# A change to a kernel

A Trainium2 kernel in raw Bass. Each change is traced through the code before it is run; then its result is given, and at the end why.

## The inputs

From the reference program:

~~~python
kernel_name = 'mk_xattn_seq_d1_seqx_r8_237627'
_drawn_inputs = setup_inputs
def setup_inputs(seed: int=0):
    np.random.seed(seed)
    _w = jnp.asarray
    def _rec_inputs():
        import jax
        import jax.numpy as jnp
        _rk = jax.random.key(seed)
        x = -0.0002928 + 1 * jax.random.normal(jax.random.fold_in(_rk, 1), (64, 64, 256), jnp.float32)
        _lenS = 64 - jax.random.randint(jax.random.fold_in(_rk, 7), (64,), 0, max(1, 64 // 4) + 1, jnp.int32)
        _lenS2 = 64 - jax.random.randint(jax.random.fold_in(_rk, 8), (64,), 0, max(1, 64 // 4) + 1, jnp.int32)
        _ctx_2048P = jax.random.normal(jax.random.fold_in(_rk, 11), (64, 16, 256), jnp.float32)
        _ctx_2048c = jax.random.dirichlet(jax.random.fold_in(_rk, 511), 0.3 * jnp.ones((16,), jnp.float32), (64, 64))
        _ctx_2048t = jnp.einsum('bsk,bkd->bsd', _ctx_2048c, _ctx_2048P)
        _ctx_2048t = _ctx_2048t * jax.lax.rsqrt(jnp.mean(jnp.square(_ctx_2048t)) + 1e-12) * 0.953939
        ctx_2048 = -1.39393e-06 + 0.999914 * (_ctx_2048t + 0.3 * jax.random.normal(jax.random.fold_in(_rk, 611), (64, 64, 256), jnp.float32))
        return (x, ctx_2048)
    x, ctx_2048 = _rec_inputs()
    def _L0_xattn_setup():
        import jax, jax.numpy as jnp
        import numpy as np
        N, C, S, S2, H, CTX = (4, 64, 256, 256, 8, 64)
        EPS = 1e-05
        key = jax.random.key(seed)
        ks = jax.random.split(key, 6)
        sd = lambda fan: 1.0 / np.sqrt(fan)
        return {'input': jax.random.normal(ks[0], (N, C, S), jnp.float32), 'context': jax.random.normal(ks[1], (N, CTX, S2), jnp.float32), 'gamma': jnp.ones((C,), jnp.float32), 'beta': jnp.zeros((C,), jnp.float32), 'Wq': jax.random.normal(ks[2], (C * H, C), jnp.float32) * sd(C), 'bq': jnp.zeros((C * H,), jnp.float32), 'Wkv': jax.random.normal(ks[3], (C * H * 2, CTX), jnp.float32) * sd(CTX), 'bkv': jnp.zeros((C * H * 2,), jnp.float32), 'Wo': jax.random.normal(ks[4], (C, C * H), jnp.float32) * sd(C * H), 'bo': jnp.zeros((C,), jnp.float32)}
    _L0_xattn_all = _L0_xattn_setup()
    _L0_xattn_in = {k: v for k, v in _L0_xattn_all.items() if k in ('gamma', 'beta', 'Wq', 'bq', 'Wkv', 'bkv', 'Wo', 'bo')}
    del _L0_xattn_all
    return {'x': x, 'ctx_2048': ctx_2048, 'L0_xattn_gamma': _L0_xattn_in['gamma'], 'L0_xattn_beta': _L0_xattn_in['beta'], 'L0_xattn_Wq': _L0_xattn_in['Wq'], 'L0_xattn_bq': _L0_xattn_in['bq'], 'L0_xattn_Wkv': _L0_xattn_in['Wkv'], 'L0_xattn_bkv': _L0_xattn_in['bkv'], 'L0_xattn_Wo': _L0_xattn_in['Wo'], 'L0_xattn_bo': _L0_xattn_in['bo']}
def setup_inputs(seed=0):
    import zlib
    import numpy as np
    out = dict(_drawn_inputs(seed))
    spreads = {'L0_xattn_gamma': (1.0, 0.2),
     'L0_xattn_beta': (0.0, 0.1),
     'L0_xattn_bq': (0.0, 0.1),
     'L0_xattn_bkv': (0.0, 0.1),
     'L0_xattn_bo': (0.0, 0.1)}
    factors = {}
    for name, (base, spread) in spreads.items():
        noise = np.random.default_rng([zlib.crc32(name.encode()), seed]).standard_normal(out[name].shape)
        drawn = base * np.exp(spread * noise) if base else spread * noise
        out[name] = jnp.asarray(drawn.astype(out[name].dtype))
    for name, factor in factors.items():
        out[name] = (out[name] * factor).astype(out[name].dtype)
    return out
~~~

## The kernel

This version passes the check below.

~~~python
from contextlib import ExitStack
import concourse.bass as bass
from concourse import mybir
F32 = mybir.dt.float32
ALU = mybir.AluOpType
ACT = mybir.ActivationFunctionType
AX = mybir.AxisListType
B, C, S = 64, 64, 256
K, CK = 256, 64
H = 8
EPS = 1e-5
SCALE = float(C) ** -0.5
PS = 2
NPAIR = B // PS
UNITS = PS * H
STEPS = UNITS // 2
QT = S // 128
HP = H // 2
KB = K // 32
QB = 4
PAIRS_OF_BANKS = 2
SLOTS = 4
MIXES = 4
def at(kind, *times):
    return [(time, kind, i) for i, time in enumerate(times)]
PE_ORDER = (at('scores', 0.00, 1.12, 3.45, 4.98, 7.20, 10.10, 10.87, 13.52)
            + at('mix', 18.00, 18.76, 20.22, 21.75, 22.51, 23.96, 24.73, 25.42) + at('project_out', 30.21)
            + at('project_in', -4.44, -3.75) + at('mean', -16.22) + at('var', -15.24))
ACT_ORDER = (at('exp', 1.93, 3.39, 5.57, 7.31, 9.13, 12.04, 13.84, 15.63) + at('t', -2.59, -0.79, 1.00, 1.43)
             + at('z', 26.50, 27.24))
DVE_ORDER = (at('weights', -2.64, 0.96) + at('max', 0.98, 2.44, 4.61, 6.36, 8.18, 11.09, 11.92, 14.52)
             + at('recip', 4.28, 6.30, 8.04, 9.87, 10.78, 13.60, 15.35, 18.38)
             + at('turn', 7.19, 9.01, 9.93, 12.75, 13.66, 15.41, 19.42, 21.45) + at('moments', -30.11)
             + at('mean_var', -28.73) + at('spread', -15.74) + at('sample_var', -14.19)
             + at('turn_context', 4.34) + at('result', 32.64))
POOL_ORDER = (at('divide', 5.51, 6.92, 8.33, 10.63, 12.04, 13.80, 15.54, 18.58) + at('root', -12.01)
              + at('norm', -10.47, -6.26))
SYNC_ORDER = (at('load_x', -5.06) + at('load_c', 14.52) + at('load_ct', 5.14) + at('spread_context', 4.94)
              + at('residual', 24.64) + at('store', 33.14))
def in_order(order):
    return sorted(order, key=lambda work: work[0] % UNITS)
class Pair:
    def __init__(self, j, c):
        self.j, self.c = j, c
    def shift(self, n):
        return Pair(self.j, self.c + n)
    def exists(self):
        return not isinstance(self.j, int) or 0 <= self.c < NPAIR
    def first(self):
        return isinstance(self.j, int) and self.c == 0
    def parity(self):
        return self.c % 2
    def count(self, per_pair, k):
        return self.j * (2 * per_pair) + (per_pair * self.c + k)
    def dma_count(self, k):
        return self.j * 16 + 16 * (self.c // 2 + k)
    def rows(self):
        return self.j * (2 * PS) + PS * self.c
def work(pair, order):
    for at, kind, item in in_order(order):
        owner = pair.shift(-int(at // UNITS))
        if owner.exists():
            yield kind, item, owner
def wait(eng, sem, value):
    if not isinstance(value, int) or value > 0:
        eng.wait_ge(sem, value)
def on_both_halves(vector):
    return vector.unsqueeze(0).broadcast_to([2, C])
def walk(eng, steps):
    for c in range(-3, 3):
        steps(Pair(0, c))
    with eng.Fori(0, (NPAIR - 8) // 2) as j:
        steps(Pair(j, 3))
        steps(Pair(j, 4))
    for c in range(NPAIR - 5, NPAIR + 2):
        steps(Pair(0, c))
def build(nc, x, ctx, gamma, beta, Wq, bq, Wkv, bkv, Wo, bo, out):
    stack = ExitStack()
    with stack:
        def sb(name, shape, dt=F32):
            return stack.enter_context(nc.sbuf_tensor(name, shape, dt))
        def pb(name, shape):
            return stack.enter_context(nc.psum_tensor(name, shape, F32))
        def sem(name):
            return stack.enter_context(nc.semaphore(name))
        wq2 = sb("wq2", [128, HP, 2, C])
        wk = sb("wk", [128, HP, CK])
        wv2 = sb("wv2", [128, HP, 2, CK])
        wo = sb("wo", [C, H * C])
        bq_col = sb("bq_col", [128, HP])
        bv_col = sb("bv_col", [128, HP])
        bo2 = sb("bo2", [128, 1])
        gamma2 = sb("gamma2", [128, 1])
        beta_col = sb("beta_col", [C, 1])
        gamma_scaled = sb("gamma_scaled", [128, 1])
        qk = sb("qk", [128, H, CK])
        qk_gamma = sb("qk_gamma", [128, H, CK])
        d_part = sb("d_part", [128, HP])
        d_col = sb("d_col", [128, HP])
        wo_t2 = sb("wo_t2", [128, HP, 2, C])
        u = sb("u", [128, HP, C])
        out_bias = sb("out_bias", [128, 1])
        ident = sb("ident", [128, 128])
        ones = sb("ones", [128, 128])
        minus_half = sb("minus_half", [128, PS])
        x2 = [sb(f"x2_{i}", [128, PS, S]) for i in range(2)]
        c2 = [sb(f"c2_{i}", [128, PS, K]) for i in range(2)]
        x_res = [sb(f"x_res_{i}", [128, S]) for i in range(2)]
        ctx_rows = sb("ctx_rows", [128, PS, 2, K // QB])
        ctx_turned = sb("ctx_turned", [128, KB // QB, PS, C])
        ctx_keys = [sb(f"ctx_keys_{i}", [128, KB, PS, C]) for i in range(2)]
        moments = sb("moments", [128, PS, 6])
        mean_var = sb("mean_var", [128, PS, 2])
        mean = sb("mean", [128, PS])
        centred = sb("centred", [128, PS])
        squared = sb("squared", [128, PS])
        spread = sb("spread", [128, PS])
        variance = sb("variance", [128, PS])
        rstd = sb("rstd", [128, PS])
        xhat = sb("xhat", [128, PS, S])
        t = [sb(f"t_{i}", [128, HP, PS, S]) for i in range(2)]
        neg_max = sb("neg_max", [128, STEPS, 2 * QT])
        denom = sb("denom", [128, STEPS, 2 * QT])
        recip = sb("recip", [128, STEPS, 2 * QT])
        probs = sb("probs", [128, SLOTS, 2 * QT, K])
        probs_t = [sb(f"probs_t_{i}", [128, PS, KB, 2, HP, QT, 32]) for i in range(2)]
        z_sb = sb("z_sb", [128, PS, HP, S])
        y = [sb(f"y_{i}", [128, S]) for i in range(2)]
        fill = [pb(f"fill_{i}", [128, 2, 512]) for i in range(PAIRS_OF_BANKS)]
        z = pb("z", [128, QB, 512])
        qk_loaded = sem("qk_loaded")
        weights_loaded = sem("weights_loaded")
        x_loaded = [sem(f"x_loaded_{i}") for i in range(2)]
        c_loaded = [sem(f"c_loaded_{i}") for i in range(2)]
        ctx_rows_loaded = sem("ctx_rows_loaded")
        ctx_keys_loaded = [sem(f"ctx_keys_loaded_{i}") for i in range(2)]
        x_res_loaded = [sem(f"x_res_loaded_{i}") for i in range(2)]
        y_free = [sem(f"y_free_{i}") for i in range(2)]
        consts_ready = sem("consts_ready")
        w_mm = sem("w_mm")
        w_act = sem("w_act")
        w_dve = sem("w_dve")
        moments_ready = sem("moments_ready")
        mean_var_ready = sem("mean_var_ready")
        mean_summed = sem("mean_summed")
        centred_ready = sem("centred_ready")
        squared_ready = sem("squared_ready")
        spread_ready = sem("spread_ready")
        var_summed = sem("var_summed")
        variance_ready = sem("variance_ready")
        rstd_ready = sem("rstd_ready")
        xhat_ready = sem("xhat_ready")
        ctx_turned_ready = sem("ctx_turned_ready")
        projected = sem("projected")
        t_ready = sem("t_ready")
        scored = sem("scored")
        max_ready = sem("max_ready")
        exp_ready = sem("exp_ready")
        recip_ready = sem("recip_ready")
        probs_ready = sem("probs_ready")
        turned = sem("turned")
        mixed = sem("mixed")
        z_ready = sem("z_ready")
        summed_out = sem("summed_out")
        y_ready = sem("y_ready")
        qk_weights = [(gamma2[:, :], on_both_halves(gamma))] + [
            (wq2[:, :, i, :], Wq.rearrange("(p r) c -> r p c", r=128)) for i in range(2)]
        out_weights = [(wo[:, :], Wo), (bv_col[:, :], bkv[H * C:2 * H * C].rearrange("(p r) -> r p", r=128)),
                       (bo2[:, :], on_both_halves(bo))]
        k_weights = [(wk[:, :, :], Wkv[0:H * C, :].rearrange("(p r) c -> r p c", r=128))]
        v_weights = [(beta_col[:, :], beta.unsqueeze(1)), (bq_col[:, :], bq.rearrange("(p r) -> r p", r=128))] + [
            (wv2[:, :, i, :], Wkv[H * C:2 * H * C, :].rearrange("(p r) c -> r p c", r=128)) for i in range(2)]
        QK_DMAS = len(qk_weights) + len(k_weights)
        OTHER_DMAS = len(out_weights) + len(v_weights)
        def load_weights(eng, weights, loaded):
            for dst, src in weights:
                eng.dma_start(dst, src, allow_slow_non_contiguous=True).then_inc(loaded, 16)
        block = stack.enter_context(nc.Block())
        @block.sync
        def _(sync):
            def load_x(pair, row):
                p = pair.parity()
                src = x[bass.ds(row, PS), :, :].rearrange("s c q -> c s q")
                for half in range(2):
                    sync.dma_start(x2[p][64 * half:64 * half + 64, :, :], src).then_inc(x_loaded[p], 16)
            def load_c(pair, row):
                p = pair.parity()
                src = ctx[bass.ds(row, PS), :, :].rearrange("s c q -> c s q")
                for half in range(2):
                    sync.dma_start(c2[p][64 * half:64 * half + 64, :, :], src).then_inc(c_loaded[p], 16)
            def load_ct(row):
                for g in range(QB):
                    src = ctx[bass.ds(row, PS), :, K // QB * g:K // QB * (g + 1)].rearrange("s (e j) k -> j s e k", j=32)
                    sync.dma_start(ctx_rows[32 * g:32 * g + 32, :, :, :], src).then_inc(ctx_rows_loaded, 16)
            load_x(Pair(0, 0), 0)
            for p in range(2):
                sync.sem_inc(y_free[p], 16)
            load_weights(sync, k_weights, qk_loaded)
            load_c(Pair(0, 0), 0)
            load_weights(sync, v_weights, weights_loaded)
            load_x(Pair(0, 1), 2)
            load_ct(0)
            load_c(Pair(0, 1), 2)
            AHEAD = {"load_x": 2, "load_c": 2, "load_ct": 1}
            def steps(pair):
                rows = {}
                for kind, item, owner in work(pair, SYNC_ORDER):
                    if kind != "spread_context":
                        row = owner.shift(AHEAD.get(kind, 0)).rows()
                        rows[kind] = row if isinstance(row, int) else sync.snap(row)
                for kind, item, owner in work(pair, SYNC_ORDER):
                    p = owner.parity()
                    if kind == "load_x" and owner.shift(2).exists():
                        wait(sync, xhat_ready, owner.count(PS, PS))
                        load_x(owner.shift(2), rows[kind])
                    elif kind == "load_c" and owner.shift(2).exists():
                        wait(sync, scored, owner.count(STEPS, STEPS))
                        load_c(owner.shift(2), rows[kind])
                    elif kind == "load_ct" and owner.shift(1).exists():
                        wait(sync, ctx_turned_ready, owner.count(1, 1))
                        load_ct(rows[kind])
                    elif kind == "spread_context":
                        wait(sync, ctx_turned_ready, owner.count(1, 1))
                        for g in range(QB):
                            for a in range(QB):
                                sync.dma_start(ctx_keys[p][32 * a:32 * a + 32, 2 * g:2 * g + 2, :, :],
                                               ctx_turned[32 * g:32 * g + 32, :, :, :]).then_inc(ctx_keys_loaded[p], 16)
                    elif kind == "residual":
                        if owner.shift(-2).exists():
                            wait(sync, y_ready, owner.shift(-2).count(1, 1))
                        sync.dma_start(x_res[p][:, :], x[bass.ds(rows[kind], PS), :, :].rearrange("s c q -> (s c) q")
                                       ).then_inc(x_res_loaded[p], 16)
                    elif kind == "store":
                        wait(sync, y_ready, owner.count(1, 1))
                        sync.dma_start(out[bass.ds(rows[kind], PS), :, :].rearrange("s c q -> (s c) q"),
                                       y[p][:, :]).then_inc(y_free[p], 16)
            walk(sync, steps)
            for p in range(2):
                sync.wait_ge(y_free[p], 16 * (NPAIR // 2 + 1))
        @block.tensor
        def _(pe):
            def query_key_products():
                pe.wait_ge(qk_loaded, 16 * QK_DMAS)
                for h in range(H):
                    r = 64 * (h % 2)
                    mm = pe.matmul(fill[0][:, h % 2, CK * (h // 2):CK * (h // 2) + CK],
                                   wq2[r:r + 64, h // 2, :, :], wk[r:r + 64, h // 2, :], start=True, stop=True)
                mm.then_inc(w_mm, 1)
                pe.wait_ge(weights_loaded, 16 * OTHER_DMAS)
                for p in range(HP):
                    mm = pe.transpose(fill[1][:, 1, C * p:C * p + C], wo[:, 128 * p:128 * p + 128], ident[0:64, 0:64])
                mm.then_inc(w_mm, 1)
                pe.wait_ge(w_act, 3)
                for p in range(HP):
                    pe.matmul(fill[1][:, 0, p:p + 1], qk[0:64, 2 * p:2 * p + 2, :], beta_col[:, :], start=True, stop=True)
                for p in range(HP):
                    for r in (0, 64):
                        mm = pe.matmul(fill[1][r:r + 64, 0, HP + p:HP + p + 1], wk[r:r + 64, p, :],
                                       bq_col[r:r + 64, p:p + 1], start=True, stop=True)
                mm.then_inc(w_mm, 1)
                pe.wait_ge(w_dve, 1)
            def output_value_products():
                pe.wait_ge(w_act, 5)
                pe.wait_ge(w_dve, 3)
                banks = (fill[1][:, 1, :], fill[0][:, 1, :])
                for h in range(H):
                    r = 64 * (h % 2)
                    mm = pe.matmul(banks[h % 2][:, C * (h // 2):C * (h // 2) + C],
                                   wv2[r:r + 64, h // 2, :, :], wo_t2[r:r + 64, h // 2, 0, :], start=True, stop=True)
                mm.then_inc(w_mm, 1)
                for p in range(HP):
                    mm = pe.matmul(fill[1][:, 0, 0:1], wo_t2[:, p, :, :], bv_col[:, p:p + 1],
                                   start=(p == 0), stop=(p == HP - 1))
                mm.then_inc(w_mm, 1)
            def scores(pair, k):
                s, hp, p = k // HP, k % HP, pair.parity()
                banks = fill[k % PAIRS_OF_BANKS]
                if k == 0:
                    wait(pe, c_loaded[p], pair.dma_count(1) * 2)
                if s == 0:
                    wait(pe, t_ready, pair.count(HP, hp + 1))
                if pair.first() and k == 0:
                    pe.wait_ge(w_act, 7)
                if pair.first() and k == 1:
                    pe.wait_ge(w_dve, 4)
                owner, before = (pair, k - PAIRS_OF_BANKS) if k >= PAIRS_OF_BANKS else (pair.shift(-1), k - PAIRS_OF_BANKS + STEPS)
                if owner.exists():
                    wait(pe, exp_ready, owner.count(UNITS, 2 * before + 2))
                for qt in range(QT):
                    for o in range(2):
                        r = 64 * o
                        mm = pe.matmul(banks[:, o, K * qt:K * qt + K], t[p][r:r + 64, hp, s, 128 * qt:128 * qt + 128],
                                       c2[p][r:r + 64, s, :], start=True, stop=True)
                mm.then_inc(scored, 1)
            def project_in(pair, i):
                if i == 0:
                    wait(pe, xhat_ready, pair.count(PS, PS))
                if pair.shift(-2).exists():
                    wait(pe, z_ready, pair.shift(-2).count(2, i + 1))
                for o in range(2):
                    r = 64 * o
                    hp = 2 * i + o
                    mm = pe.matmul(z[:, hp, :], qk_gamma[r:r + 64, 2 * hp:2 * hp + 2, :], xhat[r:r + 64, :, :],
                                   start=True, stop=True)
                mm.then_inc(projected, 1)
            def mix(pair, i):
                s, p = i // MIXES, pair.parity()
                if i == 0:
                    wait(pe, turned, pair.count(STEPS, HP))
                    wait(pe, ctx_keys_loaded[p], pair.dma_count(1) * (4 * QB))
                    if pair.shift(-1).exists():
                        wait(pe, y_ready, pair.shift(-1).count(1, 1))
                    if pair.shift(1).exists():
                        wait(pe, t_ready, pair.shift(1).count(HP, HP))
                    if pair.shift(2).exists():
                        wait(pe, variance_ready, pair.shift(2).count(1, 1))
                elif i == MIXES:
                    wait(pe, turned, pair.count(STEPS, STEPS))
                for b in range(KB // MIXES * (i % MIXES), KB // MIXES * (i % MIXES + 1)):
                    for g in range(2):
                        for a in range(QB):
                            r = 32 * a
                            mm = pe.matmul(z[64 * g:64 * g + 64, a, S * s:S * s + S], ctx_keys[p][r:r + 32, b, s, :],
                                           probs_t[p][r:r + 32, s, b, g, :, :, :], start=(b == 0), stop=(b == KB - 1))
                if i % MIXES == MIXES - 1:
                    mm.then_inc(mixed, 1)
            def project_out(pair):
                wait(pe, z_ready, pair.count(2, 2))
                if pair.shift(2).exists():
                    wait(pe, t_ready, pair.shift(2).count(HP, 1))
                for hp in range(HP):
                    for s in range(PS):
                        mm = pe.matmul(z[64 * s:64 * s + 64, 0, 0:S], u[:, hp, :], z_sb[:, s, hp, :],
                                       start=(hp == 0), stop=(hp == HP - 1))
                mm.then_inc(summed_out, 1)
            def sum_means(pair):
                wait(pe, mean_var_ready, pair.count(PS, PS))
                if pair.shift(-1).exists():
                    wait(pe, t_ready, pair.shift(-1).count(HP, 2))
                if pair.shift(-1).exists():
                    wait(pe, variance_ready, pair.shift(-1).count(1, 1))
                pe.matmul(z[:, 1, 0:PS], ones[:, :], mean_var[:, :, 0], start=True, stop=True).then_inc(mean_summed, 1)
            def sum_spreads(pair):
                wait(pe, spread_ready, pair.count(1, 1))
                pe.matmul(z[:, 1, PS:2 * PS], ones[:, :], spread[:, :], start=True, stop=True).then_inc(var_summed, 1)
            def steps(pair):
                for kind, item, owner in work(pair, PE_ORDER):
                    if kind == "scores":
                        scores(owner, item)
                    elif kind == "mix":
                        mix(owner, item)
                    elif kind == "project_out":
                        project_out(owner)
                    elif kind == "project_in":
                        if owner.first():
                            if item == 0:
                                query_key_products()
                            else:
                                output_value_products()
                        project_in(owner, item)
                    elif kind == "mean":
                        sum_means(owner)
                    else:
                        sum_spreads(owner)
            pe.wait_ge(consts_ready, 4)
            walk(pe, steps)
        @block.scalar
        def _(act):
            def query_key_steps():
                act.wait_ge(qk_loaded, 16 * QK_DMAS)
                act.mul(gamma_scaled[:, :], gamma2[:, :], SCALE).then_inc(w_act, 1)
                act.wait_ge(w_mm, 1)
                for i in range(2):
                    act.copy(qk[:, i::2, :], fill[0][:, i, 0:HP * CK].rearrange("r (p c) -> r p c", p=HP)
                             ).then_inc(w_act, 1)
                act.wait_ge(w_mm, 2)
                for i in range(2):
                    act.copy(wo_t2[:, :, i, :], fill[1][:, 1, 0:HP * C].rearrange("r (p c) -> r p c", p=HP)
                             ).then_inc(w_act, 1)
                act.wait_ge(w_dve, 3)
            def output_value_steps():
                act.wait_ge(w_mm, 4)
                banks = (fill[1][:, 1, :], fill[0][:, 1, :])
                for i in range(2):
                    r = 64 * i
                    act.copy(u[r:r + 64, :, :], banks[i][r:r + 64, 0:HP * C].rearrange("r (p c) -> r p c", p=HP)
                             ).then_inc(w_act, 1)
            def exponentials(pair, k):
                wait(act, max_ready, pair.count(STEPS, k + 1))
                owner, before = (pair, k - SLOTS) if k >= SLOTS else (pair.shift(-1), k - SLOTS + STEPS)
                if owner.exists():
                    wait(act, turned, owner.count(STEPS, before + 1))
                for o in range(2):
                    bank = fill[k % PAIRS_OF_BANKS][:, o, :]
                    for qt in range(QT):
                        g = QT * o + qt
                        ins = act.activation(probs[:, k % SLOTS, g, :], bank[:, K * qt:K * qt + K], ACT.Exp,
                                             bias=neg_max[:, k, g:g + 1], accum_out=denom[:, k, g:g + 1])
                    ins.then_inc(exp_ready, 1)
            def query_rows(pair, hp):
                if hp % 2 == 0:
                    wait(act, projected, pair.count(HP // 2, hp // 2 + 1))
                if pair.shift(-2).exists():
                    wait(act, scored, pair.shift(-2).count(STEPS, HP + hp + 1))
                act.activation(t[pair.parity()][:, hp, :, :], z[:, hp, :], ACT.Identity,
                               bias=d_col[:, hp:hp + 1]).then_inc(t_ready, 1)
            def copy_z(pair, i):
                wait(act, mixed, pair.count(PS, PS))
                if i == 0 and pair.shift(-1).exists():
                    wait(act, summed_out, pair.shift(-1).count(1, 1))
                act.copy(z_sb[:, :, :, :].rearrange("p s h (t a j) -> p a (s h t) j", t=QT, a=QB)[:, 2 * i:2 * i + 2, :, :],
                         z[:, 2 * i:2 * i + 2, :].rearrange("p a (g j) -> p a g j", j=32)).then_inc(z_ready, 1)
            def steps(pair):
                for kind, item, owner in work(pair, ACT_ORDER):
                    if kind == "t":
                        if owner.first():
                            if item == 0:
                                query_key_steps()
                            elif item == 2:
                                output_value_steps()
                        query_rows(owner, item)
                    elif kind == "exp":
                        exponentials(owner, item)
                    else:
                        copy_z(owner, item)
            load_weights(act, qk_weights, qk_loaded)
            load_weights(act, out_weights, weights_loaded)
            walk(act, steps)
        @block.vector
        def _(dve):
            def query_key_steps():
                dve.wait_ge(w_act, 3)
                dve.tensor_scalar(qk_gamma[:, :, :], qk[:, :, :], gamma_scaled[:, 0:1], None, ALU.mult
                                  ).then_inc(w_dve, 1)
                dve.wait_ge(w_mm, 3)
                dve.tensor_scalar(d_part[:, :], fill[1][:, 0, 0:HP], SCALE, None, ALU.mult).then_inc(w_dve, 1)
                dve.wait_ge(w_dve, 2)
                dve.scalar_tensor_tensor(out=d_col[:, :], in0=fill[1][:, 0, HP:2 * HP], scalar=SCALE, in1=d_part[:, :],
                                         op0=ALU.mult, op1=ALU.add).then_inc(w_dve, 1)
            def output_value_steps():
                dve.wait_ge(w_mm, 5)
                dve.tensor_tensor(out_bias[:, :], fill[1][:, 0, 0:1], bo2[:, :], ALU.add).then_inc(w_dve, 1)
            def row_max(pair, k):
                wait(dve, scored, pair.count(STEPS, k + 1))
                dve.tensor_reduce(neg_max[:, k, :],
                                  fill[k % PAIRS_OF_BANKS][:, :, :].rearrange("p o (t k) -> p (o t) k", t=QT),
                                  AX.X, ALU.max, negate=True).then_inc(max_ready, 1)
            def reciprocal(pair, k):
                wait(dve, exp_ready, pair.count(UNITS, 2 * k + 2))
                dve.reciprocal(recip[:, k, :], denom[:, k, :]).then_inc(recip_ready, 1)
            def turn(pair, k):
                wait(dve, probs_ready, pair.count(STEPS, k + 1))
                s, hp, p = k // HP, k % HP, pair.parity()
                if hp == 0 and pair.shift(-2).exists():
                    wait(dve, mixed, pair.shift(-2).count(PS, s + 1))
                dve.transpose(probs_t[p][:, s, :, :, hp, :, :].rearrange("p b o t j -> p o t b j"),
                              probs[:, k % SLOTS, :, :].rearrange("p (o t) (b j) -> p o t b j", t=QT, j=32)
                              ).then_inc(turned, 1)
            def turn_context(pair):
                wait(dve, ctx_rows_loaded, pair.count(16 * QB, 16 * QB))
                if pair.shift(-1).exists():
                    before = pair.shift(-1)
                    wait(dve, ctx_keys_loaded[before.parity()], before.dma_count(1) * (4 * QB))
                dve.transpose(ctx_turned[:, :, :, :].rearrange("p b s (e j) -> p (s e) b j", j=32),
                              ctx_rows[:, :, :, :].rearrange("p s e (b i) -> p (s e) b i", i=32)).then_inc(ctx_turned_ready, 1)
            def channel_moments(pair):
                p = pair.parity()
                wait(dve, x_loaded[p], pair.dma_count(1) * 2)
                for s in range(PS):
                    dve.bn_stats(moments[:, s, :], x2[p][:, s, :]).then_inc(moments_ready, 1)
            def channel_mean_var(pair):
                for s in range(PS):
                    dve.bn_aggr(mean_var[:, s, :], moments[:, s, :]).then_inc(mean_var_ready, 1)
            def channel_spread(pair):
                wait(dve, mean_summed, pair.count(1, 1))
                if pair.shift(-1).exists():
                    wait(dve, xhat_ready, pair.shift(-1).count(PS, PS))
                dve.tensor_copy(mean[:, :], z[:, 1, 0:PS]).then_inc(centred_ready, 1)
                dve.tensor_tensor(centred[:, :], mean_var[:, :, 0], z[:, 1, 0:PS], ALU.subtract
                                  ).then_inc(centred_ready, 1)
                wait(dve, centred_ready, pair.count(2, 2))
                dve.tensor_tensor(squared[:, :], centred[:, :], centred[:, :], ALU.mult).then_inc(squared_ready, 1)
                wait(dve, squared_ready, pair.count(1, 1))
                dve.tensor_tensor(spread[:, :], squared[:, :], mean_var[:, :, 1], ALU.add).then_inc(spread_ready, 1)
            def sample_variance(pair):
                wait(dve, var_summed, pair.count(1, 1))
                dve.tensor_scalar(variance[:, :], z[:, 1, PS:2 * PS], EPS, None, ALU.add).then_inc(variance_ready, 1)
            def result(pair):
                p = pair.parity()
                wait(dve, summed_out, pair.count(1, 1))
                wait(dve, x_res_loaded[p], pair.dma_count(1))
                wait(dve, y_free[p], pair.dma_count(1))
                dve.scalar_tensor_tensor(out=y[p][:, :], in0=z[:, 0, 0:S], scalar=out_bias[:, 0:1], in1=x_res[p][:, :],
                                         op0=ALU.add, op1=ALU.add).then_inc(y_ready, 1)
            def steps(pair):
                for kind, item, owner in work(pair, DVE_ORDER):
                    if kind == "weights":
                        if owner.first() and item == 0:
                            query_key_steps()
                        elif owner.first():
                            output_value_steps()
                    elif kind == "max":
                        row_max(owner, item)
                    elif kind == "recip":
                        reciprocal(owner, item)
                    elif kind == "turn":
                        turn(owner, item)
                    elif kind == "moments":
                        channel_moments(owner)
                        wait(dve, moments_ready, owner.count(PS, PS))
                    elif kind == "mean_var":
                        channel_mean_var(owner)
                    elif kind == "spread":
                        channel_spread(owner)
                    elif kind == "sample_var":
                        sample_variance(owner)
                    elif kind == "turn_context":
                        turn_context(owner)
                    elif kind == "result":
                        result(owner)
            walk(dve, steps)
        @block.gpsimd
        def _(pool):
            pool.memset(ident[:, :], 0.0).then_inc(consts_ready, 1)
            pool.memset(ones[:, :], 1.0 / 128).then_inc(consts_ready, 1)
            pool.memset(minus_half[:, :], -0.5).then_inc(consts_ready, 1)
            pool.wait_ge(consts_ready, 3)
            pool.affine_select(out=ident[:, :], in_=ident[:, :], compare_op=ALU.not_equal, fill=1.0, base=0,
                               pattern=[[-1, 128]], channel_multiplier=1).then_inc(consts_ready, 1)
            def divide(pair, k):
                wait(pool, recip_ready, pair.count(STEPS, k + 1))
                p = probs[:, k % SLOTS, :, :]
                pool.tensor_tensor(p, p, recip[:, k, :].unsqueeze(2).broadcast_to([128, 2 * QT, K]), ALU.mult
                                   ).then_inc(probs_ready, 1)
            def inverse_root(pair):
                wait(pool, variance_ready, pair.count(1, 1))
                wait(pool, x_loaded[pair.parity()], pair.dma_count(1) * 2)
                if pair.shift(-1).exists():
                    wait(pool, xhat_ready, pair.shift(-1).count(PS, PS))
                    wait(pool, projected, pair.shift(-1).count(HP // 2, HP // 2))
                pool.tensor_tensor(rstd[:, :], variance[:, :], minus_half[:, :], ALU.pow).then_inc(rstd_ready, 1)
            def normalise(pair, s):
                p = pair.parity()
                pool.tensor_scalar(xhat[:, s, :], x2[p][:, s, :], mean[:, s:s + 1], rstd[:, s:s + 1],
                                   ALU.subtract, ALU.mult).then_inc(xhat_ready, 1)
            def steps(pair):
                for kind, item, owner in work(pair, POOL_ORDER):
                    if kind == "divide":
                        divide(owner, item)
                    elif kind == "root":
                        inverse_root(owner)
                        wait(pool, rstd_ready, owner.count(1, 1))
                    else:
                        normalise(owner, item)
            walk(pool, steps)
_INS = ["x", "ctx_2048", "L0_xattn_gamma", "L0_xattn_beta", "L0_xattn_Wq", "L0_xattn_bq", "L0_xattn_Wkv",
        "L0_xattn_bkv", "L0_xattn_Wo", "L0_xattn_bo"]
def kernel(**inputs):
    import numpy as np
    import concourse.bacc as bacc
    from concourse.bass_utils import run_bass_kernel_spmd
    nc = bacc.Bacc("TRN2", target_bir_lowering=False, num_devices=1)
    arrays, args = {}, []
    for name in _INS:
        a = np.ascontiguousarray(inputs[name])
        arrays[f"in_{name}"] = a
        args.append(nc.dram_tensor(f"in_{name}", a.shape, mybir.dt.from_np(a.dtype), kind="ExternalInput").ap())
    args.append(nc.dram_tensor("out", (B, C, S), F32, kind="ExternalOutput").ap())
    build(nc, *args)
    r = run_bass_kernel_spmd(nc, [arrays], core_ids=[0])
    return r.results[0]["out"]
~~~

## The check

Each version is built for the chip and then run in the instruction-level simulator with its race detector on. The run must end, and the outputs must be finite and agree with the reference within bounds. A version can fail by a data race, a semaphore race, a deadlock, NaN or inf, wrong values, a read of memory that it has not written, or a refusal by the build. The simulator fills memory that was never written with NaN and refuses most reads of bytes that still belong to an earlier tile.

## Change 1, to the kernel above

~~~diff
--- before.py
+++ after.py
@@ -21,6 +21,7 @@
 PAIRS_OF_BANKS = 2
 SLOTS = 4
 MIXES = 4
+WARM_UP = 12
 def at(kind, *times):
     return [(time, kind, i) for i, time in enumerate(times)]
 PE_ORDER = (at('scores', 0.00, 1.12, 3.45, 4.98, 7.20, 10.10, 10.87, 13.52)
@@ -28,7 +29,7 @@
             + at('project_in', -4.44, -3.75) + at('mean', -16.22) + at('var', -15.24))
 ACT_ORDER = (at('exp', 1.93, 3.39, 5.57, 7.31, 9.13, 12.04, 13.84, 15.63) + at('t', -2.59, -0.79, 1.00, 1.43)
              + at('z', 26.50, 27.24))
-DVE_ORDER = (at('weights', -2.64, 0.96) + at('max', 0.98, 2.44, 4.61, 6.36, 8.18, 11.09, 11.92, 14.52)
+DVE_ORDER = (at('max', 0.98, 2.44, 4.61, 6.36, 8.18, 11.09, 11.92, 14.52)
              + at('recip', 4.28, 6.30, 8.04, 9.87, 10.78, 13.60, 15.35, 18.38)
              + at('turn', 7.19, 9.01, 9.93, 12.75, 13.66, 15.41, 19.42, 21.45) + at('moments', -30.11)
              + at('mean_var', -28.73) + at('spread', -15.74) + at('sample_var', -14.19)
@@ -165,11 +166,11 @@
         y_ready = sem("y_ready")
         qk_weights = [(gamma2[:, :], on_both_halves(gamma))] + [
             (wq2[:, :, i, :], Wq.rearrange("(p r) c -> r p c", r=128)) for i in range(2)]
+        k_weights = [(wk[:, :, :], Wkv[0:H * C, :].rearrange("(p r) c -> r p c", r=128)),
+                     (beta_col[:, :], beta.unsqueeze(1)), (bq_col[:, :], bq.rearrange("(p r) -> r p", r=128))]
         out_weights = [(wo[:, :], Wo), (bv_col[:, :], bkv[H * C:2 * H * C].rearrange("(p r) -> r p", r=128)),
                        (bo2[:, :], on_both_halves(bo))]
-        k_weights = [(wk[:, :, :], Wkv[0:H * C, :].rearrange("(p r) c -> r p c", r=128))]
-        v_weights = [(beta_col[:, :], beta.unsqueeze(1)), (bq_col[:, :], bq.rearrange("(p r) -> r p", r=128))] + [
-            (wv2[:, :, i, :], Wkv[H * C:2 * H * C, :].rearrange("(p r) c -> r p c", r=128)) for i in range(2)]
+        v_weights = [(wv2[:, :, i, :], Wkv[H * C:2 * H * C, :].rearrange("(p r) c -> r p c", r=128)) for i in range(2)]
         QK_DMAS = len(qk_weights) + len(k_weights)
         OTHER_DMAS = len(out_weights) + len(v_weights)
         def load_weights(eng, weights, loaded):
@@ -197,9 +198,9 @@
                 sync.sem_inc(y_free[p], 16)
             load_weights(sync, k_weights, qk_loaded)
             load_c(Pair(0, 0), 0)
-            load_weights(sync, v_weights, weights_loaded)
             load_x(Pair(0, 1), 2)
             load_ct(0)
+            load_weights(sync, v_weights, weights_loaded)
             load_c(Pair(0, 1), 2)
             AHEAD = {"load_x": 2, "load_c": 2, "load_ct": 1}
             def steps(pair):
@@ -239,6 +240,9 @@
                 sync.wait_ge(y_free[p], 16 * (NPAIR // 2 + 1))
         @block.tensor
         def _(pe):
+            def warm_up():
+                for _ in range(WARM_UP):
+                    pe.matmul(fill[1][:, 1, 0:128], ones[:, :], ones[:, :], start=True, stop=True)
             def query_key_products():
                 pe.wait_ge(qk_loaded, 16 * QK_DMAS)
                 for h in range(H):
@@ -246,10 +250,7 @@
                     mm = pe.matmul(fill[0][:, h % 2, CK * (h // 2):CK * (h // 2) + CK],
                                    wq2[r:r + 64, h // 2, :, :], wk[r:r + 64, h // 2, :], start=True, stop=True)
                 mm.then_inc(w_mm, 1)
-                pe.wait_ge(weights_loaded, 16 * OTHER_DMAS)
-                for p in range(HP):
-                    mm = pe.transpose(fill[1][:, 1, C * p:C * p + C], wo[:, 128 * p:128 * p + 128], ident[0:64, 0:64])
-                mm.then_inc(w_mm, 1)
+            def query_key_biases():
                 pe.wait_ge(w_act, 3)
                 for p in range(HP):
                     pe.matmul(fill[1][:, 0, p:p + 1], qk[0:64, 2 * p:2 * p + 2, :], beta_col[:, :], start=True, stop=True)
@@ -258,18 +259,22 @@
                         mm = pe.matmul(fill[1][r:r + 64, 0, HP + p:HP + p + 1], wk[r:r + 64, p, :],
                                        bq_col[r:r + 64, p:p + 1], start=True, stop=True)
                 mm.then_inc(w_mm, 1)
-                pe.wait_ge(w_dve, 1)
+            def turn_output_weights():
+                pe.wait_ge(weights_loaded, 16 * OTHER_DMAS)
+                pe.wait_ge(consts_ready, 4)
+                pe.wait_ge(t_ready, HP)
+                for p in range(HP):
+                    mm = pe.transpose(z[:, 3, C * p:C * p + C], wo[:, 128 * p:128 * p + 128], ident[0:64, 0:64])
+                mm.then_inc(w_mm, 1)
             def output_value_products():
                 pe.wait_ge(w_act, 5)
-                pe.wait_ge(w_dve, 3)
-                banks = (fill[1][:, 1, :], fill[0][:, 1, :])
                 for h in range(H):
                     r = 64 * (h % 2)
-                    mm = pe.matmul(banks[h % 2][:, C * (h // 2):C * (h // 2) + C],
+                    mm = pe.matmul(z[:, 2 + h % 2, C * (h // 2):C * (h // 2) + C],
                                    wv2[r:r + 64, h // 2, :, :], wo_t2[r:r + 64, h // 2, 0, :], start=True, stop=True)
                 mm.then_inc(w_mm, 1)
                 for p in range(HP):
-                    mm = pe.matmul(fill[1][:, 0, 0:1], wo_t2[:, p, :, :], bv_col[:, p:p + 1],
+                    mm = pe.matmul(z[:, 0, 0:1], wo_t2[:, p, :, :], bv_col[:, p:p + 1],
                                    start=(p == 0), stop=(p == HP - 1))
                 mm.then_inc(w_mm, 1)
             def scores(pair, k):
@@ -279,10 +284,8 @@
                     wait(pe, c_loaded[p], pair.dma_count(1) * 2)
                 if s == 0:
                     wait(pe, t_ready, pair.count(HP, hp + 1))
-                if pair.first() and k == 0:
-                    pe.wait_ge(w_act, 7)
                 if pair.first() and k == 1:
-                    pe.wait_ge(w_dve, 4)
+                    pe.wait_ge(w_dve, 3)
                 owner, before = (pair, k - PAIRS_OF_BANKS) if k >= PAIRS_OF_BANKS else (pair.shift(-1), k - PAIRS_OF_BANKS + STEPS)
                 if owner.exists():
                     wait(pe, exp_ready, owner.count(UNITS, 2 * before + 2))
@@ -346,23 +349,32 @@
             def steps(pair):
                 for kind, item, owner in work(pair, PE_ORDER):
                     if kind == "scores":
+                        if owner.first() and item == 2:
+                            turn_output_weights()
+                        elif owner.first() and item == 4:
+                            output_value_products()
                         scores(owner, item)
                     elif kind == "mix":
                         mix(owner, item)
                     elif kind == "project_out":
                         project_out(owner)
                     elif kind == "project_in":
-                        if owner.first():
-                            if item == 0:
-                                query_key_products()
-                            else:
-                                output_value_products()
+                        if owner.first() and item == 0:
+                            pe.wait_ge(w_dve, 1)
+                        elif owner.shift(-1).first() and item == 0:
+                            pe.wait_ge(w_act, 7)
+                            pe.wait_ge(w_dve, 4)
                         project_in(owner, item)
                     elif kind == "mean":
                         sum_means(owner)
+                        if owner.first():
+                            query_key_products()
                     else:
                         sum_spreads(owner)
-            pe.wait_ge(consts_ready, 4)
+                        if owner.first():
+                            query_key_biases()
+            pe.wait_ge(consts_ready, 2)
+            warm_up()
             walk(pe, steps)
         @block.scalar
         def _(act):
@@ -373,17 +385,16 @@
                 for i in range(2):
                     act.copy(qk[:, i::2, :], fill[0][:, i, 0:HP * CK].rearrange("r (p c) -> r p c", p=HP)
                              ).then_inc(w_act, 1)
-                act.wait_ge(w_mm, 2)
+            def output_weight_steps():
+                act.wait_ge(w_mm, 3)
                 for i in range(2):
-                    act.copy(wo_t2[:, :, i, :], fill[1][:, 1, 0:HP * C].rearrange("r (p c) -> r p c", p=HP)
+                    act.copy(wo_t2[:, :, i, :], z[:, 3, 0:HP * C].rearrange("r (p c) -> r p c", p=HP)
                              ).then_inc(w_act, 1)
-                act.wait_ge(w_dve, 3)
             def output_value_steps():
                 act.wait_ge(w_mm, 4)
-                banks = (fill[1][:, 1, :], fill[0][:, 1, :])
                 for i in range(2):
                     r = 64 * i
-                    act.copy(u[r:r + 64, :, :], banks[i][r:r + 64, 0:HP * C].rearrange("r (p c) -> r p c", p=HP)
+                    act.copy(u[r:r + 64, :, :], z[r:r + 64, 2 + i, 0:HP * C].rearrange("r (p c) -> r p c", p=HP)
                              ).then_inc(w_act, 1)
             def exponentials(pair, k):
                 wait(act, max_ready, pair.count(STEPS, k + 1))
@@ -413,18 +424,20 @@
             def steps(pair):
                 for kind, item, owner in work(pair, ACT_ORDER):
                     if kind == "t":
-                        if owner.first():
-                            if item == 0:
-                                query_key_steps()
-                            elif item == 2:
-                                output_value_steps()
+                        if owner.first() and item == 0:
+                            act.wait_ge(w_dve, 3)
                         query_rows(owner, item)
                     elif kind == "exp":
+                        if owner.first() and item == 2:
+                            output_weight_steps()
+                        elif owner.first() and item == 4:
+                            output_value_steps()
                         exponentials(owner, item)
                     else:
                         copy_z(owner, item)
             load_weights(act, qk_weights, qk_loaded)
             load_weights(act, out_weights, weights_loaded)
+            query_key_steps()
             walk(act, steps)
         @block.vector
         def _(dve):
@@ -432,14 +445,20 @@
                 dve.wait_ge(w_act, 3)
                 dve.tensor_scalar(qk_gamma[:, :, :], qk[:, :, :], gamma_scaled[:, 0:1], None, ALU.mult
                                   ).then_inc(w_dve, 1)
-                dve.wait_ge(w_mm, 3)
+            def query_key_bias_steps():
+                dve.wait_ge(w_mm, 2)
                 dve.tensor_scalar(d_part[:, :], fill[1][:, 0, 0:HP], SCALE, None, ALU.mult).then_inc(w_dve, 1)
                 dve.wait_ge(w_dve, 2)
                 dve.scalar_tensor_tensor(out=d_col[:, :], in0=fill[1][:, 0, HP:2 * HP], scalar=SCALE, in1=d_part[:, :],
                                          op0=ALU.mult, op1=ALU.add).then_inc(w_dve, 1)
+            def first_normalise():
+                dve.wait_ge(rstd_ready, 1)
+                for s in range(PS):
+                    dve.tensor_scalar(xhat[:, s, :], x2[0][:, s, :], mean[:, s:s + 1], rstd[:, s:s + 1],
+                                      ALU.subtract, ALU.mult).then_inc(xhat_ready, 1)
             def output_value_steps():
                 dve.wait_ge(w_mm, 5)
-                dve.tensor_tensor(out_bias[:, :], fill[1][:, 0, 0:1], bo2[:, :], ALU.add).then_inc(w_dve, 1)
+                dve.tensor_tensor(out_bias[:, :], z[:, 0, 0:1], bo2[:, :], ALU.add).then_inc(w_dve, 1)
             def row_max(pair, k):
                 wait(dve, scored, pair.count(STEPS, k + 1))
                 dve.tensor_reduce(neg_max[:, k, :],
@@ -494,13 +513,10 @@
                                          op0=ALU.add, op1=ALU.add).then_inc(y_ready, 1)
             def steps(pair):
                 for kind, item, owner in work(pair, DVE_ORDER):
-                    if kind == "weights":
-                        if owner.first() and item == 0:
-                            query_key_steps()
-                        elif owner.first():
+                    if kind == "max":
+                        row_max(owner, item)
+                        if owner.first() and item == 4:
                             output_value_steps()
-                    elif kind == "max":
-                        row_max(owner, item)
                     elif kind == "recip":
                         reciprocal(owner, item)
                     elif kind == "turn":
@@ -514,6 +530,10 @@
                         channel_spread(owner)
                     elif kind == "sample_var":
                         sample_variance(owner)
+                        if owner.first():
+                            query_key_steps()
+                            first_normalise()
+                            query_key_bias_steps()
                     elif kind == "turn_context":
                         turn_context(owner)
                     elif kind == "result":
@@ -551,7 +571,8 @@
                         inverse_root(owner)
                         wait(pool, rstd_ready, owner.count(1, 1))
                     else:
-                        normalise(owner, item)
+                        if not owner.first():
+                            normalise(owner, item)
             walk(pool, steps)
 _INS = ["x", "ctx_2048", "L0_xattn_gamma", "L0_xattn_beta", "L0_xattn_Wq", "L0_xattn_bq", "L0_xattn_Wkv",
         "L0_xattn_bkv", "L0_xattn_Wo", "L0_xattn_bo"]
~~~

### Trace

1. Hunks in order.
- `WARM_UP = 12` is added, and the `weights` entries leave `DVE_ORDER`.
- `beta_col` and `bq_col` move from `v_weights` (`weights_loaded`) to `k_weights` (`qk_loaded`). The `v_weights` load is issued after `load_ct(0)`.
- PE gains `warm_up` into `fill[1][:, 1, 0:128]`. The setup is split into `query_key_products`, `query_key_biases`, `turn_output_weights` (z bank 3) and `output_value_products` (z banks 2, 3, 0). The score gates change to `w_dve` 3 only.
- PE `steps` places these pieces anew. The start waits for `consts_ready` 2, not 4.
- ACT: `query_key_steps` runs before `walk`, `output_weight_steps` before exp 2, `output_value_steps` before exp 4. `w_dve` 3 is waited for before t 0.
- DVE: key steps, `first_normalise` and bias steps follow the first `sample_var`. `output_value_steps` follows max 4.
- Pool skips `normalise` for pair 0.

2. Program order comes from `time % 16` and the owner shift.
- PE, c=-2: mean(0), key products. c=-1: var(0), biases, project_in(0) 0 and 1, mean(1). c=0: scores 0, var(1), scores 1, turn weights, scores 2, 3, value products, scores 4, 5, 6, project_in(1), scores 7, mean(2). No mix falls at c=0, since its owner would be -1.
- ACT, c=-1: t0, t1. c=0: t2, t3, exp0, exp1, weight copies, exp2, exp3, value copies, exp4, exp5, t0(1) and so on.
- DVE, c=-2: moments(0), mean_var(0). c=-1: spread(0), sample_var(0), key steps, normalise, bias steps, moments(1), mean_var(1). c=0: spread(1), max0, sample_var(1), moments(2), max1, mean_var(2), recip0, turn_context, max2, recip1, max3, turn0, recip2, max4, value step.
- Inside the `Fori`, `first()` is false because `j` is no int, so every special piece runs once.

3. DMA counts. `QK_DMAS` = 3 + 3 = 6, so PE and ACT wait for 96 on `qk_loaded`, and six DMAs give 96. `OTHER_DMAS` = 3 + 2 = 5, so 80 on `weights_loaded`. Both waits need the full total, so no partial mixture of the two queues can satisfy them. `beta_col` and `bq_col` are read after PE's own `pe.wait_ge(qk_loaded, 16 * QK_DMAS)`. Closed.

4. Step counts. `w_mm`: products 1, biases 2, transposes 3, value products 4, bias product 5. Waits: ACT 1, 3, 4; DVE 2, 5. `w_act`: 1 to 3 for gamma and qk, 4 and 5 for `wo_t2`, 6 and 7 for `u`; waits 3, 5, 7. `w_dve`: 1 qk_gamma, 2 d_part, 3 d_col, 4 out_bias; waits 1, 2, 3, 4. Each number matches its new producer.

5. Does the warm-up read `ones` too early? Pool increments `consts_ready` with `ident` (1), `ones` (2), `minus_half` (3) and the select (4). The Trainium skill's GPSIMD page says completion, which gates a semaphore waiter, needs all eight cores' writes landed; the tensor-engine page gives GPSIMD a strict FIFO per core, so completion 2 covers `ones`. The first reader of `ident` on PE is the transpose, after `pe.wait_ge(consts_ready, 4)`. The output is 128 fp32 columns in one bank, never read. The next write there is scores 1 by PE itself, and the Trainium skill's PSUM page says matmul writes land in issue order. Closed.

6. Start-up deadlock? mean(0) needs `mean_var_ready` 2 from DVE at c=-2, which needs only x. Key products then give `w_mm` 1, ACT reaches `w_act` 3. DVE spread(0) needs only mean(0), and var(0) on PE precedes the biases' `w_act` 3 wait. DVE then takes sample_var(0), key steps (`w_act` 3), normalise (`rstd_ready` 1 from Pool root(0), which needs variance 1 and x_loaded), and bias steps (`w_mm` 2, issued on PE before project_in). PE project_in(0) needs `w_dve` 1 and `xhat_ready` 2, both earlier on DVE than the bias steps. ACT t0 needs `w_dve` 3 and `projected` 1. No engine waits for a later item of another.

7. Pair 0's normalise on DVE. `mean` is DVE's own write, completed at `wait(dve, centred_ready, pair.count(2, 2))`. `x2[0]` was waited for at 32 in moments(0). `rstd` is waited for. Overwrites: root(1) waits for `xhat_ready` 2 before `rstd`, and spread(1) waits for `xhat_ready` 2 before `mean`. `load_x` for pair 2 into `x2[0]` waits for the same 2. The fp32 `tensor_scalar` with two fp32 `[128,1]` scalars is legal on VectorE, whose two scalars must share a dtype.

8. Can two incrementers of `xhat_ready` race? DVE makes it 1 and 2. Pool's first increment, to 3, is for pair 1 after `wait(pool, xhat_ready, pair.shift(-1).count(PS, PS))` in root(1), so Pool cannot supply either of the first two. Waits for 2 are met only by DVE, waits for 4 by DVE's then Pool's. That root also waits for `projected` 2, which protects `xhat` against project_in(0)'s reads. The skipped Pool work leaves no other wait behind.

9. The fill banks. `fill[0]` holds qk products; ACT's reads end at `w_act` 3, for which PE waits in the biases before scores 0. The dropped `w_act` 7 gate guarded `fill[0][:, 1]` as a u bank, and u now lives in z. `fill[1][:, 0]` bias sums are read by DVE until `w_dve` 3, for which scores 1 waits. Closed.

10. z at the turn: is bank 3 still read by t3? `pe.wait_ge(t_ready, HP)` needs all four, and t2 and t3 precede exp0 on ACT, so it can be met. DVE meanwhile may read bank 1 for sample_var(1); the transposes go only to bank 3, columns 0 to 255, so there is no collision. ACT copies bank 3 after `w_mm` 3, and PE rewrites it only after `w_act` 5.

11. Value products: even heads use rows 0 to 63 into bank 2, odd heads rows 64 to 127 into bank 3, so each bank keeps one row tile in this group. Bank 0 takes the bias product while ACT may read 2 and 3 after `w_mm` 4: different banks. DVE reads bank 0 after 5. ACT takes u rows 0:64 from bank 2 and 64:128 from bank 3, the same mapping as the old pair of banks. wv2, bo2 and bv_col follow `weights_loaded` 80 directly or through `w_mm` 5.

12. Reuse of z: project_in(1) writes all four banks after `w_act` 7 and `w_dve` 4, and `xhat_ready` 4 implies variance(1) has left bank 1. Are the two gates reachable? scores 4 waits for exp2 (`exp_ready` 6), and exp2 follows weight copies needing `w_mm` 3, already issued. max4 needs scored 5, so the DVE value step is reached. ACT's value copies follow exp3, which needs max3 and scores 3, earlier on PE. scores 6 waits for exp4 (10), after those copies. `xhat_ready` 4 needs Pool divides 0 to 2 first, hence recip2, which DVE issues before max4 after exp2. No cycle.

13. Late consumers: project_out(0) at c=1 uses `u`, after PE's `w_act` 7. `result(0)` reads `out_bias` after `summed_out`, which follows PE's `w_dve` 4, so DVE's own write is complete. The loop trips and the tail c=59 to 65 use unchanged lines.

14. No fault remains. The riskiest new access is the use of z banks as scratch between project_in(0) and project_in(1); `pe.wait_ge(t_ready, HP)` closes its entry, and `w_act` 7 with `w_dve` 4 its exit. The next risk is the shared `xhat_ready`, ordered by Pool's wait in root(1). The forecast is a pass.

Verdict before the run: it passes the check (chance of passing: 88 in 100).

### Result

The version passed the check. It also gave the right result on a Trainium2 chip.

## Why change 1 passed

A near version failed with a data race:

~~~text
PsumBankConflict: PSUM bank conflict (core 0): Activation READ(z) and the earlier PE WRITE(z) both use PSUM bank 6, partitions 0-31, and nothing orders them: the earlier instruction is PE instruction #72 and engine Activation is only synchronized with PE instructions through #68.
Prior Instruction I-563 :  PE Matmult out=[dt.float32@z_set+1280:[[2048, 128], [1, 1]]] in=[dt.float32@bv_col_set+3:[[4, 128], [1, 1]], dt.float32@wo_t2_set+384:[[512, 128], [1, 128]]] start_tensor_calc=False stop_tensor_calc=True tile_size=(128, 128) tile_position=(0, 0)  update:S[w_mm]++1
[cut]
~~~

From that version to this one:

~~~diff
--- before.py
+++ after.py
@@ -275,5 +275,5 @@
                 mm.then_inc(w_mm, 1)
                 for p in range(HP):
-                    mm = pe.matmul(z[:, 2, 256:257], wo_t2[:, p, :, :], bv_col[:, p:p + 1],
+                    mm = pe.matmul(z[:, 0, 0:1], wo_t2[:, p, :, :], bv_col[:, p:p + 1],
                                    start=(p == 0), stop=(p == HP - 1))
                 mm.then_inc(w_mm, 1)
@@ -362,5 +362,5 @@
                         if owner.first() and item == 0:
                             pe.wait_ge(w_dve, 1)
-                        elif owner.shift(-1).first() and item == 1:
+                        elif owner.shift(-1).first() and item == 0:
                             pe.wait_ge(w_act, 7)
                             pe.wait_ge(w_dve, 4)
@@ -459,5 +459,5 @@
             def output_value_steps():
                 dve.wait_ge(w_mm, 5)
-                dve.tensor_tensor(out_bias[:, :], z[:, 2, 256:257], bo2[:, :], ALU.add).then_inc(w_dve, 1)
+                dve.tensor_tensor(out_bias[:, :], z[:, 0, 0:1], bo2[:, :], ALU.add).then_inc(w_dve, 1)
             def row_max(pair, k):
                 wait(dve, scored, pair.count(STEPS, k + 1))
~~~

The easiest place to break was the setup scratch in `z`. In the near version the bias product went to `z[:, 2, 256:257]`, in the bank that also holds the even heads' value products. ACT copies that bank after `act.wait_ge(w_mm, 4)`, while the bias matmuls carry the fifth `w_mm` increment. Nothing orders ACT's `Activation READ(z)` with them. The message's prior instruction writes `z_set+1280`, which is 2 × 512 + 256 elements, reads `bv_col_set+3`, and updates `w_mm`: the last of the four bias matmuls. It puts both accesses in PSUM bank 6, so disjoint columns do not help. The rule that one bank may not be used by two engines at once comes from the message, and the PSUM page says the same per bank and quadrant.

Here the product goes to `z[:, 0, 0:1]`. ACT's copies read only `z[r:r + 64, 2 + i, ...]`, banks 2 and 3, and DVE reads bank 0 only after `dve.wait_ge(w_mm, 5)`.

Moving the scratch to bank 0 makes the gate's place matter: project_in item 0 writes banks 0 and 1 of `z`, so `pe.wait_ge(w_dve, 4)` must stand before item 0. There it keeps `out_bias`'s read ahead of the overwrite. `pe.wait_ge(w_act, 7)` guards banks 2 and 3, which item 1 writes, and moves along with it.

The trace in hindsight. The forecast was right. Step 11 decided it: "Bank 0 takes the bias product while ACT may read 2 and 3 after `w_mm` 4: different banks"; step 12 closed the exit with both gates.

Step 8 holds: `xhat_ready` 4 is 2 from DVE and 2 from Pool. Step 13 is false in "the tail c=59 to 65": `NPAIR` is 64 // 2 = 32, so `range(NPAIR - 5, NPAIR + 2)` gives c=27 to 33. The slip does not touch the forecast, since no special piece runs in that tail. 

The pass settles, for the simulator, the shared `xhat_ready` of step 8 and the start-up order of step 6; the chip run gave the right result too.

To carry over. When setup results move into shared PSUM scratch, list for each bank the engine that reads it and the semaphore count it waits for, and check that no later matmul to the same bank, even at other columns, is issued before that read is waited for.
